# Layer-1 dense matmuls and the next tile's first transposes moved in among the interaction products, with the pack copies on the vector and scalar engines rescheduled to match

A Trainium2 kernel in raw Bass, reviewed for correctness before it was run.

## The reference

~~~python
import numpy as np
import jax
import jax.numpy as jnp
def _softmax(x, axis=-1):
    return jax.nn.softmax(x, axis=axis)
def _gelu(x):
    return jax.nn.gelu(x, approximate=True)
def _silu(x):
    return jax.nn.silu(x)
def _sigmoid(x):
    return jax.nn.sigmoid(x)
def _layernorm(x, axis=-1, eps=1e-05):
    m = jnp.mean(x, axis=axis, keepdims=True)
    v = jnp.var(x, axis=axis, keepdims=True)
    return (x - m) / jnp.sqrt(v + eps)
def _scatter_add(tgt, idx, src, axis=0):
    return tgt.at[idx].add(src)
def _segment_sum(src, seg, n):
    return jax.ops.segment_sum(src, seg, n)
kernel_name = 'mk_dlrm_tower_d1_rec_r8_2b502e'
def setup_inputs(seed: int=0):
    np.random.seed(seed)
    _w = jnp.asarray
    def _rec_inputs():
        import jax
        import jax.numpy as jnp
        _tk = jax.random.key(seed)
        ids = jnp.stack([jax.random.randint(jax.random.fold_in(_tk, 200 + f), (512,), 0, v, jnp.int32) for f, v in enumerate([12500, 12500, 1000, 125000, 1250, 12500, 1250, 12500, 1250, 12500, 1000, 12500, 1000, 1000, 1250, 1000, 1000, 12500, 1250, 12500, 1250, 1250, 1250, 1250, 1000, 1000])], axis=1)
        tbl_0 = 0.05 * jax.random.normal(jax.random.fold_in(_tk, 500 + 0), (12500, 128), jnp.float32)
        tbl_1 = 0.05 * jax.random.normal(jax.random.fold_in(_tk, 500 + 1), (12500, 128), jnp.float32)
        tbl_2 = 0.05 * jax.random.normal(jax.random.fold_in(_tk, 500 + 2), (1000, 128), jnp.float32)
        tbl_3 = 0.05 * jax.random.normal(jax.random.fold_in(_tk, 500 + 3), (125000, 128), jnp.float32)
        tbl_4 = 0.05 * jax.random.normal(jax.random.fold_in(_tk, 500 + 4), (1250, 128), jnp.float32)
        tbl_5 = 0.05 * jax.random.normal(jax.random.fold_in(_tk, 500 + 5), (12500, 128), jnp.float32)
        tbl_6 = 0.05 * jax.random.normal(jax.random.fold_in(_tk, 500 + 6), (1250, 128), jnp.float32)
        tbl_7 = 0.05 * jax.random.normal(jax.random.fold_in(_tk, 500 + 7), (12500, 128), jnp.float32)
        tbl_8 = 0.05 * jax.random.normal(jax.random.fold_in(_tk, 500 + 8), (1250, 128), jnp.float32)
        tbl_9 = 0.05 * jax.random.normal(jax.random.fold_in(_tk, 500 + 9), (12500, 128), jnp.float32)
        tbl_10 = 0.05 * jax.random.normal(jax.random.fold_in(_tk, 500 + 10), (1000, 128), jnp.float32)
        tbl_11 = 0.05 * jax.random.normal(jax.random.fold_in(_tk, 500 + 11), (12500, 128), jnp.float32)
        tbl_12 = 0.05 * jax.random.normal(jax.random.fold_in(_tk, 500 + 12), (1000, 128), jnp.float32)
        tbl_13 = 0.05 * jax.random.normal(jax.random.fold_in(_tk, 500 + 13), (1000, 128), jnp.float32)
        tbl_14 = 0.05 * jax.random.normal(jax.random.fold_in(_tk, 500 + 14), (1250, 128), jnp.float32)
        tbl_15 = 0.05 * jax.random.normal(jax.random.fold_in(_tk, 500 + 15), (1000, 128), jnp.float32)
        tbl_16 = 0.05 * jax.random.normal(jax.random.fold_in(_tk, 500 + 16), (1000, 128), jnp.float32)
        tbl_17 = 0.05 * jax.random.normal(jax.random.fold_in(_tk, 500 + 17), (12500, 128), jnp.float32)
        tbl_18 = 0.05 * jax.random.normal(jax.random.fold_in(_tk, 500 + 18), (1250, 128), jnp.float32)
        tbl_19 = 0.05 * jax.random.normal(jax.random.fold_in(_tk, 500 + 19), (12500, 128), jnp.float32)
        tbl_20 = 0.05 * jax.random.normal(jax.random.fold_in(_tk, 500 + 20), (1250, 128), jnp.float32)
        tbl_21 = 0.05 * jax.random.normal(jax.random.fold_in(_tk, 500 + 21), (1250, 128), jnp.float32)
        tbl_22 = 0.05 * jax.random.normal(jax.random.fold_in(_tk, 500 + 22), (1250, 128), jnp.float32)
        tbl_23 = 0.05 * jax.random.normal(jax.random.fold_in(_tk, 500 + 23), (1250, 128), jnp.float32)
        tbl_24 = 0.05 * jax.random.normal(jax.random.fold_in(_tk, 500 + 24), (1000, 128), jnp.float32)
        tbl_25 = 0.05 * jax.random.normal(jax.random.fold_in(_tk, 500 + 25), (1000, 128), jnp.float32)
        _rk = jax.random.fold_in(_tk, 7)
        r_dense_features = -0.000520686 + 1.00062 * jax.random.normal(jax.random.fold_in(_rk, 101), (512, 128), jnp.float32)
        W_top1 = 0.0405887 * jax.random.normal(jax.random.fold_in(_tk, 801), (607, 512), jnp.float32)
        W_top2 = 0.0441942 * jax.random.normal(jax.random.fold_in(_tk, 802), (512, 256), jnp.float32)
        W_top3 = 0.0625 * jax.random.normal(jax.random.fold_in(_tk, 803), (256, 1), jnp.float32)
        b_top1 = jnp.zeros((512,), jnp.float32)
        b_top2 = jnp.zeros((256,), jnp.float32)
        return (r_dense_features, ids, tbl_0, tbl_1, tbl_2, tbl_3, tbl_4, tbl_5, tbl_6, tbl_7, tbl_8, tbl_9, tbl_10, tbl_11, tbl_12, tbl_13, tbl_14, tbl_15, tbl_16, tbl_17, tbl_18, tbl_19, tbl_20, tbl_21, tbl_22, tbl_23, tbl_24, tbl_25, W_top1, b_top1, W_top2, b_top2, W_top3)
    r_dense_features, ids, tbl_0, tbl_1, tbl_2, tbl_3, tbl_4, tbl_5, tbl_6, tbl_7, tbl_8, tbl_9, tbl_10, tbl_11, tbl_12, tbl_13, tbl_14, tbl_15, tbl_16, tbl_17, tbl_18, tbl_19, tbl_20, tbl_21, tbl_22, tbl_23, tbl_24, tbl_25, W_top1, b_top1, W_top2, b_top2, W_top3 = _rec_inputs()
    def _L0_rec_setup():
        import jax, jax.numpy as jnp
        import numpy as np
        F = 26
        key = jax.random.key(seed)
        k1, k2 = jax.random.split(key)
        B, D = (2048, 128)
        dense_features = jax.random.normal(k1, (B, D), dtype=jnp.float32)
        sparse_features = jax.random.normal(k2, (B, F, D), dtype=jnp.float32)
        return {'dense_features': dense_features, 'sparse_features': sparse_features}
    _L0_rec_all = _L0_rec_setup()
    _L0_rec_in = {k: v for k, v in _L0_rec_all.items() if k in ()}
    del _L0_rec_all
    return {'r_dense_features': r_dense_features, 'ids': ids, 'tbl_0': tbl_0, 'tbl_1': tbl_1, 'tbl_2': tbl_2, 'tbl_3': tbl_3, 'tbl_4': tbl_4, 'tbl_5': tbl_5, 'tbl_6': tbl_6, 'tbl_7': tbl_7, 'tbl_8': tbl_8, 'tbl_9': tbl_9, 'tbl_10': tbl_10, 'tbl_11': tbl_11, 'tbl_12': tbl_12, 'tbl_13': tbl_13, 'tbl_14': tbl_14, 'tbl_15': tbl_15, 'tbl_16': tbl_16, 'tbl_17': tbl_17, 'tbl_18': tbl_18, 'tbl_19': tbl_19, 'tbl_20': tbl_20, 'tbl_21': tbl_21, 'tbl_22': tbl_22, 'tbl_23': tbl_23, 'tbl_24': tbl_24, 'tbl_25': tbl_25, 'W_top1': W_top1, 'b_top1': b_top1, 'W_top2': W_top2, 'b_top2': b_top2, 'W_top3': W_top3}
def reference(r_dense_features, ids, tbl_0, tbl_1, tbl_2, tbl_3, tbl_4, tbl_5, tbl_6, tbl_7, tbl_8, tbl_9, tbl_10, tbl_11, tbl_12, tbl_13, tbl_14, tbl_15, tbl_16, tbl_17, tbl_18, tbl_19, tbl_20, tbl_21, tbl_22, tbl_23, tbl_24, tbl_25, W_top1, b_top1, W_top2, b_top2, W_top3):
    import jax
    import jax.numpy as jnp
    def _L0_rec_ref(dense_features, sparse_features):
        import jax, jax.numpy as jnp
        import numpy as np
        F = 26
        B, D = dense_features.shape
        combined = jnp.concatenate((dense_features[:, None, :], sparse_features), axis=1)
        interactions = jnp.einsum('bfd,bgd->bfg', combined, combined)
        iu, ju = jnp.triu_indices(F + 1, k=1)
        interactions_flat = interactions[:, iu, ju]
        return jnp.concatenate((dense_features, interactions_flat), axis=1)
    e = jnp.stack([tbl_0[ids[:, 0]], tbl_1[ids[:, 1]], tbl_2[ids[:, 2]], tbl_3[ids[:, 3]], tbl_4[ids[:, 4]], tbl_5[ids[:, 5]], tbl_6[ids[:, 6]], tbl_7[ids[:, 7]], tbl_8[ids[:, 8]], tbl_9[ids[:, 9]], tbl_10[ids[:, 10]], tbl_11[ids[:, 11]], tbl_12[ids[:, 12]], tbl_13[ids[:, 13]], tbl_14[ids[:, 14]], tbl_15[ids[:, 15]], tbl_16[ids[:, 16]], tbl_17[ids[:, 17]], tbl_18[ids[:, 18]], tbl_19[ids[:, 19]], tbl_20[ids[:, 20]], tbl_21[ids[:, 21]], tbl_22[ids[:, 22]], tbl_23[ids[:, 23]], tbl_24[ids[:, 24]], tbl_25[ids[:, 25]]], axis=1)
    z = _L0_rec_ref(r_dense_features, e)
    z = z.reshape(z.shape[0], -1)
    h = jnp.concatenate([z, r_dense_features], axis=1)
    h = jnp.maximum(h @ W_top1 + b_top1, 0.0)
    h = jnp.maximum(h @ W_top2 + b_top2, 0.0)
    y = h @ W_top3
    return y
_drawn_inputs = setup_inputs
def setup_inputs(seed=0):
    import zlib
    import numpy as np
    out = dict(_drawn_inputs(seed))
    spreads = {'b_top1': (0.0, 0.1), 'b_top2': (0.0, 0.1)}
    factors = {}
    for name, (base, spread) in spreads.items():
        noise = np.random.default_rng([zlib.crc32(name.encode()), seed]).standard_normal(out[name].shape)
        drawn = base * np.exp(spread * noise) if base else spread * noise
        out[name] = jnp.asarray(drawn.astype(out[name].dtype))
    for name, factor in factors.items():
        out[name] = (out[name] * factor).astype(out[name].dtype)
    return out
~~~

## The kernel before

This version passed the check below.

~~~python
from contextlib import ExitStack
import numpy as np
import concourse.bass as bass
from concourse import mybir
F32 = mybir.dt.float32
F16 = mybir.dt.float16
BF16 = mybir.dt.bfloat16
I32 = mybir.dt.int32
ALU = mybir.AluOpType
ACT = mybir.ActivationFunctionType
P = 128
BATCH = 512
D = 128
TABLES = 26
SLOTS = TABLES + 1
SLOT_PITCH = 32
HID1, HID2 = 512, 256
TILES = BATCH // P
RESIDENT = 6
GATHERED = TABLES - RESIDENT
GROUP = 4
LOAD_GROUPS = [range(f, min(f + GROUP, GATHERED)) for f in range(0, GATHERED, GROUP)]
NG = len(LOAD_GROUPS)
ROWS_PER_PART = 8
MAX_RESIDENT_ROWS = 2048
KEPT = 3
QUADS = 4
MATMULS = P // QUADS
HALF = (SLOTS - 1) // 2
ROW_PITCH = 40
K_ROWS = 9
K_PAIRS = K_ROWS * HALF
K_TILES = SLOTS // K_ROWS
AFTER_DENSE, AFTER_PAIRS, AFTER_LAYER1, AFTER_LAYER2 = range(4)
FILL = [[[0], [1], [2], [3, 4]]] * (TILES - 2) + [[[0], [1], [2], []]]
LOOKUPS = [(0, 0, 4, 0), (1, 0, 4, 1), (2, 0, 4, 0), (3, 0, 3, 1), (4, 0, 3, 0), (5, 0, 2, 1),
           (5, 2, 3, 1), (3, 3, 4, 1), (4, 3, 4, 0), (5, 3, 4, 1)]
EARLY_GROUPS = {2: [0, 1, 2, 3], 3: [4]}
AT_END = {0: 6, 1: 7}
BEFORE_GROUP = {3: 8, 4: 9}
WARM_UP = 9
B1, B2, W3, ROW_ID = 0, HID1 // P, HID1 // P + HID2 // P, HID1 // P + 2 * (HID2 // P)
N_COLS = ROW_ID + ROWS_PER_PART
def build(nc, dense_t, ids, resident_ids, resident, gathered, w1_pairs, w1_dense, w2, columns, out):
    part_rows = resident[0].shape[0] // ROWS_PER_PART
    assert all(t.shape[0] == part_rows * ROWS_PER_PART <= MAX_RESIDENT_ROWS for t in resident)
    assert part_rows <= P
    with ExitStack() as ctx:
        def sb(name, shape, dt=F32):
            return ctx.enter_context(nc.sbuf_tensor(name, shape, dt))
        def sem(name):
            return ctx.enter_context(nc.semaphore(name))
        ids_sb = sb("ids_sb", [P, TILES, GATHERED], I32)
        emb = sb("emb", [P, 2, GATHERED, D])
        ident = sb("ident", [P, P])
        table = sb("table", [part_rows, RESIDENT, ROWS_PER_PART * D])
        rest = sb("rest", [part_rows, KEPT, ROWS_PER_PART * D])
        low = sb("low", [part_rows, KEPT, ROWS_PER_PART, D], BF16)
        ids_i = sb("ids_i", [part_rows, RESIDENT, BATCH], I32)
        ids_h = sb("ids_h", [part_rows, 2, BATCH], F16)
        mask = sb("mask", [part_rows, KEPT, ROWS_PER_PART, BATCH], BF16)
        known = sb("known", [D, 1 + RESIDENT, BATCH])
        xT = sb("xT", [D, 2, MATMULS, QUADS, SLOT_PITCH])
        inter_s = sb("inter_s", [P, SLOTS * (ROW_PITCH + 1) + 1])
        pairs_s = sb("pairs_s", [P, K_TILES, K_PAIRS])
        pairs = sb("pairs", [P, K_TILES, P])
        w1p_sb = sb("w1p_sb", [P, K_TILES, HID1])
        w1d_sb = sb("w1d_sb", [P, 2, HID1])
        w1_sum = sb("w1_sum", [P, HID1])
        w2_sb = sb("w2_sb", [P, HID1 // P, HID2])
        col_sb = sb("col_sb", [P, N_COLS])
        h1 = sb("h1", [P, HID1 // P, P])
        h2 = sb("h2", [P, HID2 // P, P])
        first = sb("first", [1, 2])
        y_row = sb("y_row", [1, BATCH])
        prod = ctx.enter_context(nc.psum_tensor("prod", [P, MATMULS, SLOT_PITCH], F32))
        half_bank = [prod[:, h * MATMULS // 2:(h + 1) * MATMULS // 2, :].rearrange("p j g -> p (j g)")
                     for h in range(2)]
        bank = [ctx.enter_context(nc.psum_tensor(f"bank{i}", [P, 512], F32)) for i in range(6)]
        t_bank = [bank[3], bank[4], bank[5], bank[0], bank[1]]
        pt_bank = [bank[2], half_bank[0], half_bank[1]]
        l1_bank = [bank[0], bank[1]]
        l2_bank = half_bank
        y_bank = bank[2]
        s_ids = sem("s_ids")
        s_idb = [sem(f"s_idb{r}") for r in range(RESIDENT)]
        s_table = [sem(f"s_table{r}") for r in range(RESIDENT)]
        s_dense = sem("s_dense")
        s_w1p = sem("s_w1p")
        s_w1d = sem("s_w1d")
        s_w2 = sem("s_w2")
        s_col = sem("s_col")
        s_gather = [[sem(f"s_gather{b}_{g}") for g in range(NG)] for b in range(2)]
        s_first = sem("s_first")
        s_zero = sem("s_zero")
        s_ident = sem("s_ident")
        s_pad = sem("s_pad")
        s_w1sum = sem("s_w1sum")
        s_idh = sem("s_idh")
        s_mask = sem("s_mask")
        s_rest = sem("s_rest")
        s_low = sem("s_low")
        s_look = sem("s_look")
        s_known = sem("s_known")
        s_tr = sem("s_tr")
        s_pack = [sem(f"s_pack{g}") for g in range(NG)]
        s_pack_end = sem("s_pack_end")
        s_pack_known = sem("s_pack_known")
        s_prod = sem("s_prod")
        s_blk = sem("s_blk")
        s_wrap = sem("s_wrap")
        s_pick_dve = sem("s_pick_dve")
        s_pick_act = sem("s_pick_act")
        s_ptr = sem("s_ptr")
        s_pair_dve = sem("s_pair_dve")
        s_pair_act = sem("s_pair_act")
        s_l1 = sem("s_l1")
        s_h1_act = sem("s_h1_act")
        s_h1_dve = sem("s_h1_dve")
        s_l2 = sem("s_l2")
        s_h2_act = sem("s_h2_act")
        s_h2_dve = sem("s_h2_dve")
        s_l3 = sem("s_l3")
        s_y = sem("s_y")
        s_out = sem("s_out")
        blocks = inter_s[:, 0:SLOTS * ROW_PITCH].rearrange("s (g f) -> s g f", f=ROW_PITCH)
        def upper_halves(words):
            return words.bitcast(BF16).rearrange("p (k d two) -> p k d two", k=ROWS_PER_PART, two=2)[:, :, :, 1]
        def by_row(words):
            return words.rearrange("p (k d) -> p k d", k=ROWS_PER_PART)
        def partners(k):
            first = (ROW_PITCH + 1) * K_ROWS * k + 1
            rows = inter_s[:, first:first + K_ROWS * (ROW_PITCH + 1)]
            return rows.rearrange("s (g f) -> s g f", g=K_ROWS)[:, :, 0:HALF]
        def picked(k):
            return pairs_s[:, k, :].rearrange("s (g f) -> s g f", g=K_ROWS)
        def slots(t, first, n):
            return xT[:, t % 2, :, :, first:first + n].rearrange("d j q f -> d q j f")
        def pack(t, g, half=None):
            n = len(LOAD_GROUPS[g])
            js = slice(0, MATMULS) if half is None else slice(half * MATMULS // 2, (half + 1) * MATMULS // 2)
            return (slots(t, 1 + RESIDENT + LOAD_GROUPS[g].start, n)[:, :, js, :],
                    t_bank[g][:, 0:n * P].rearrange("d (f q j) -> d q j f", f=n, q=QUADS)[:, :, js, :])
        def look_dst(n):
            _, first, end, b = LOOKUPS[n]
            return half_bank[b][:, 0:(end - first) * P]
        def lookups_for(t):
            return max(n + 1 for n, (_, first, end, _) in enumerate(LOOKUPS) if first <= t < end)
        def lookups_before(t):
            return RESIDENT + sum(t > u for u in AT_END) + (len(BEFORE_GROUP) if t == TILES - 1 else 0)
        block = ctx.enter_context(nc.Block())
        @block.sync
        def _(sp):
            sp.dma_start(ids_sb[:], ids.rearrange("(t s) f -> s t f", s=P)).then_inc(s_ids, 16)
            for r in range(RESIDENT):
                if r >= 1:
                    sp.dma_start(ids_i[:, r, :], resident_ids[r].partition_broadcast(part_rows)).then_inc(s_idb[r], 16)
                sp.dma_start(table[:, r, :], resident[r].rearrange("(p k) d -> p (k d)", k=ROWS_PER_PART)
                             ).then_inc(s_table[r], 16)
            sp.dma_start(known[:, 0, :], dense_t).then_inc(s_dense, 16)
            sp.dma_start(w1d_sb[:], w1_dense.rearrange("(c p) n -> p c n", p=P)).then_inc(s_w1d, 16)
            sp.dma_start(w1p_sb[0:K_PAIRS], w1_pairs.rearrange("(k p) n -> p k n", p=K_PAIRS)).then_inc(s_w1p, 16)
            sp.dma_start(w2_sb[:], w2.rearrange("(c p) n -> p c n", p=P)).then_inc(s_w2, 16)
            sp.wait_ge(s_y, TILES)
            sp.dma_start(out.rearrange("b o -> o b"), y_row[:]).then_inc(s_out, 16)
            sp.wait_ge(s_out, 16)
        @block.gpsimd
        def _(pool):
            nc.gpsimd.memset(ident[:], 0.0).then_inc(s_zero, 1)
            pool.wait_ge(s_zero, 1)
            nc.gpsimd.affine_select(out=ident[:], in_=ident[:], compare_op=ALU.not_equal, fill=1.0, base=0,
                                    pattern=[[-1, P]], channel_multiplier=1).then_inc(s_ident, 1)
            for b in range(2):
                nc.gpsimd.memset(xT[:, b, :, :, SLOTS:SLOT_PITCH], 0.0).then_inc(s_pad, 1)
            pool.wait_ge(s_ids, 16)
            for t in range(TILES):
                for g in range(NG):
                    if t >= 2:
                        pool.wait_ge(s_tr, NG * (t - 2) + g + 1)
                    for f in LOAD_GROUPS[g]:
                        nc.gpsimd.indirect_dma_start(
                            out=emb[:, t % 2, f, :], out_offset=None, in_=gathered[f],
                            in_offset=bass.IndirectOffsetOnAxis(ap=ids_sb[:, t, f:f + 1], axis=0),
                        ).then_inc(s_gather[t % 2][g], 16)
        @block.tensor
        def _(pe):
            def look_up(n):
                r, first, end, b = LOOKUPS[n]
                samples = slice(first * P, end * P)
                before = [m for m in range(n) if LOOKUPS[m][3] == b]
                if before:
                    pe.wait_ge(s_known, before[-1] + 1)
                pe.wait_ge(s_table[r], 16)
                for part in range(3):
                    if part == 1:
                        pe.wait_ge(s_rest, r + 1)
                    if part == 2:
                        pe.wait_ge(s_low, r + 1)
                    src = [upper_halves(table[:, r, :]), upper_halves(rest[:, r % KEPT, :]), low[:, r % KEPT]][part]
                    for k in range(ROWS_PER_PART):
                        if part == 0:
                            pe.wait_ge(s_mask, r * ROWS_PER_PART + k + 1)
                        mm = nc.tensor.matmul(look_dst(n), src[:, k, :], mask[:, r % KEPT, k, samples],
                                              start=(part == 0 and k == 0),
                                              stop=(part == 2 and k == ROWS_PER_PART - 1))
                mm.then_inc(s_look, 1)
            def turn(t, g):
                if t >= 1 and g in (3, 4):
                    pe.wait_ge((s_h1_act, s_h1_dve)[g - 3], t)
                pe.wait_ge(s_gather[t % 2][g], (t // 2 + 1) * 16 * len(LOAD_GROUPS[g]))
                for i, f in enumerate(LOAD_GROUPS[g]):
                    mm = nc.tensor.transpose(t_bank[g][:, i * P:(i + 1) * P],
                                             emb[:, t % 2, f, :], ident[:])
                mm.then_inc(s_tr, 1)
            def fill(t, place):
                for g in FILL[t][place] if t + 1 < TILES else ():
                    turn(t + 1, g)
            def interact(t):
                pe.wait_ge(s_pad, 2)
                pe.wait_ge(s_pack_known, t + 2)
                for g in range(NG):
                    pe.wait_ge(s_pack[g], t + 1)
                for i in range(MATMULS):
                    if i == MATMULS // 2:
                        pe.wait_ge(s_pack_end, t + 1)
                        pe.wait_ge(s_known, lookups_before(t))
                    for q in range(QUADS):
                        x = xT[:, t % 2, i, q, :]
                        mm = nc.tensor.matmul(prod[SLOT_PITCH * q:SLOT_PITCH * (q + 1), i, 0:SLOTS],
                                              x, x[:, 0:SLOTS], start=True, stop=True)
                mm.then_inc(s_prod, 1)
            def mlp(t):
                pe.wait_ge(s_w1sum, 1)
                pe.wait_ge(s_w1p, 16)
                def layer1(n, weights, x, last):
                    return nc.tensor.matmul(l1_bank[n // 2][:, (n % 2) * P:(n % 2 + 1) * P],
                                            weights[:, n * P:(n + 1) * P], x,
                                            start=(weights is w1_sum and n % 2 == 0), stop=last,
                                            skip_group_check=True)
                for n in range(HID1 // P):
                    layer1(n, w1_sum, known[:, 0, t * P:(t + 1) * P], False)
                fill(t, AFTER_DENSE)
                for k in range(K_TILES):
                    if k == K_TILES - 1:
                        pe.wait_ge(s_pick_dve, t + 1)
                    else:
                        pe.wait_ge(s_pick_act, t * 2 + k + 1)
                    if k == 0 and t >= 1:
                        pe.wait_ge(s_y, t)
                    nc.tensor.transpose(pt_bank[k][0:K_PAIRS, 0:P], pairs_s[:, k, :], ident[:]).then_inc(s_ptr, 1)
                    if k == 0:
                        fill(t, AFTER_PAIRS)
                pe.wait_ge(s_pair_act, t * 2 + 1)
                for n in range(HID1 // P):
                    layer1(n, w1p_sb[0:K_PAIRS, 0, :], pairs[0:K_PAIRS, 0, :], False)
                for n in range(HID1 // P):
                    for k in range(1, K_TILES):
                        if n == 0 and k == 1:
                            pe.wait_ge(s_pair_act, t * 2 + 2)
                        elif n == 0:
                            pe.wait_ge(s_pair_dve, t + 1)
                        mm = layer1(n, w1p_sb[0:K_PAIRS, k, :], pairs[0:K_PAIRS, k, :], k == K_TILES - 1)
                    if n % 2:
                        mm.then_inc(s_l1, 1)
                fill(t, AFTER_LAYER1)
                pe.wait_ge(s_w2, 16)
                for half in range(2):
                    pe.wait_ge((s_h1_act, s_h1_dve)[half], t + 1)
                    for m in range(HID2 // P):
                        for c in (2 * half, 2 * half + 1):
                            mm = nc.tensor.matmul(l2_bank[m][:, 0:P], w2_sb[:, c, m * P:(m + 1) * P], h1[:, c, :],
                                                  start=(c == 0), stop=(c == HID1 // P - 1))
                        if half == 1:
                            mm.then_inc(s_l2, 1)
                fill(t, AFTER_LAYER2)
                for m in range(HID2 // P):
                    pe.wait_ge((s_h2_act, s_h2_dve)[m], t + 1)
                    mm = nc.tensor.matmul(y_bank[0:1, 0:P], col_sb[:, W3 + m:W3 + m + 1], h2[:, m, :],
                                          start=(m == 0), stop=(m == HID2 // P - 1))
                mm.then_inc(s_l3, 1)
            pe.wait_ge(s_ident, 1)
            for _ in range(WARM_UP):
                nc.tensor.matmul(half_bank[1][:, 0:P], ident[:], ident[:], start=True, stop=True)
            for r in range(RESIDENT):
                look_up(r)
                for g in EARLY_GROUPS.get(r, ()):
                    turn(0, g)
            for t in range(TILES):
                interact(t)
                mlp(t)
                if t + 2 == TILES:
                    for g in range(3, NG):
                        look_up(BEFORE_GROUP[g])
                        turn(t + 1, g)
                elif t + 1 < TILES:
                    look_up(AT_END[t])
        @block.vector
        def _(dve):
            def pack_group(t, g):
                dve.wait_ge(s_tr, t * NG + g + 1)
                if t >= 2:
                    dve.wait_ge(s_prod, t - 1)
                if g < NG - 1:
                    nc.vector.tensor_copy(*pack(t, g)).then_inc(s_pack[g], 1)
                else:
                    nc.vector.tensor_copy(*pack(t, g, 0)).then_inc(s_pack[g], 1)
                    nc.vector.tensor_copy(*pack(t, g, 1)).then_inc(s_pack_end, 1)
            def fill(t, place):
                for g in FILL[t][place] if t + 1 < TILES else ():
                    if g % 2 == 0:
                        pack_group(t + 1, g)
            nc.vector.memset(first[:], 0.0).then_inc(s_first, 1)
            dve.wait_ge(s_col, 16)
            for r in range(RESIDENT):
                dve.wait_ge(s_idh, r + 1)
                if r >= KEPT:
                    dve.wait_ge(s_look, r - KEPT + 1)
                for k in range(ROWS_PER_PART):
                    nc.vector.tensor_scalar(mask[:, r % KEPT, k, :], ids_h[:, r % 2, :],
                                            col_sb[0:part_rows, ROW_ID + k:ROW_ID + k + 1], None,
                                            ALU.is_equal).then_inc(s_mask, 1)
                dve.wait_ge(s_table[r], 16)
                nc.vector.tensor_tensor(by_row(rest[:, r % KEPT, :]), by_row(table[:, r, :]),
                                        upper_halves(table[:, r, :]), ALU.subtract).then_inc(s_rest, 1)
                dve.wait_ge(s_rest, r + 1)
                nc.vector.tensor_tensor(low[:, r % KEPT], by_row(rest[:, r % KEPT, :]),
                                        upper_halves(rest[:, r % KEPT, :]), ALU.subtract).then_inc(s_low, 1)
            dve.wait_ge(s_w1d, 16)
            nc.vector.tensor_tensor(w1_sum[:], w1d_sb[:, 0, :], w1d_sb[:, 1, :], ALU.add).then_inc(s_w1sum, 1)
            for t in range(TILES):
                dve.wait_ge(s_prod, t + 1)
                if t >= 1:
                    dve.wait_ge(s_pick_act, t * 2)
                for rows in (slice(0, K_ROWS), slice(K_ROWS, SLOTS)):
                    nc.vector.transpose(blocks[:, rows, 0:MATMULS],
                                        prod[:, :, rows].rearrange("p j g -> p g j")).then_inc(s_blk, 1)
                dve.wait_ge(s_blk, 2 * t + 2)
                nc.vector.tensor_copy(blocks[:, SLOTS - HALF:SLOTS, SLOTS:SLOTS + HALF],
                                      blocks[:, SLOTS - HALF:SLOTS, 0:HALF]).then_inc(s_wrap, 1)
                dve.wait_ge(s_wrap, t + 1)
                nc.vector.tensor_copy(picked(2), partners(2)).then_inc(s_pick_dve, 1)
                fill(t, AFTER_DENSE)
                dve.wait_ge(s_ptr, t * K_TILES + 3)
                nc.vector.tensor_copy(pairs[0:K_PAIRS, 2, :], pt_bank[2][0:K_PAIRS, 0:P]).then_inc(s_pair_dve, 1)
                dve.wait_ge(s_l1, t * 2 + 2)
                for n in (2, 3):
                    last = nc.vector.tensor_scalar(h1[:, n, :], l1_bank[1][:, (n - 2) * P:(n - 1) * P],
                                                   col_sb[:, B1 + n:B1 + n + 1], 0.0, ALU.add, ALU.max)
                last.then_inc(s_h1_dve, 1)
                fill(t, AFTER_LAYER1)
                dve.wait_ge(s_l2, t * 2 + 2)
                nc.vector.tensor_scalar(h2[:, 1, :], l2_bank[1][:, 0:P], col_sb[:, B2 + 1:B2 + 2], 0.0,
                                        ALU.add, ALU.max).then_inc(s_h2_dve, 1)
                fill(t, AFTER_LAYER2)
                if t + 2 == TILES:
                    pack_group(t + 1, NG - 1)
        @block.scalar
        def _(act):
            def pack_group(t, g):
                act.wait_ge(s_tr, t * NG + g + 1)
                if t >= 2:
                    act.wait_ge(s_prod, t - 1)
                nc.scalar.copy(*pack(t, g)).then_inc(s_pack[g], 1)
            def fill(t, place):
                for g in FILL[t][place] if t + 1 < TILES else ():
                    if g % 2 == 1:
                        pack_group(t + 1, g)
            def pack_known(t, n):
                act.wait_ge(s_known, RESIDENT - 1 if t == 0 else lookups_for(t))
                if t >= 2:
                    act.wait_ge(s_prod, t - 1)
                nc.scalar.copy(slots(t, 0, n),
                               known[:, 0:n, t * P:(t + 1) * P].rearrange("d f (q j) -> d q j f", q=QUADS)
                               ).then_inc(s_pack_known, 1)
            def keep(n):
                r, first, end, _ = LOOKUPS[n]
                act.wait_ge(s_look, n + 1)
                nc.scalar.copy(known[:, 1 + r, first * P:end * P], look_dst(n)).then_inc(s_known, 1)
            act.dma_start(ids_i[:, 0, :], resident_ids[0].partition_broadcast(part_rows)).then_inc(s_idb[0], 16)
            act.dma_start(col_sb[:], columns).then_inc(s_col, 16)
            act.wait_ge(s_first, 1)
            nc.scalar.activation(first[0:1, 1:2], first[0:1, 0:1], ACT.Relu)
            for r in range(RESIDENT):
                act.wait_ge(s_idb[r], 16)
                if r >= 2:
                    act.wait_ge(s_mask, (r - 1) * ROWS_PER_PART)
                nc.scalar.copy(ids_h[:, r % 2, :], ids_i[:, r, :]).then_inc(s_idh, 1)
                if 2 <= r < RESIDENT - 1:
                    keep(r - 2)
            for r in range(RESIDENT - 3, RESIDENT - 1):
                for g in EARLY_GROUPS.get(r - 1, ()):
                    act.wait_ge(s_tr, g + 1)
                    nc.scalar.copy(*pack(0, g, 0 if g == NG - 1 else None)).then_inc(s_pack[g], 1)
                    if g == NG - 1:
                        nc.scalar.copy(*pack(0, g, 1)).then_inc(s_pack_end, 1)
                keep(r)
            act.wait_ge(s_dense, 16)
            pack_known(0, RESIDENT)
            act.wait_ge(s_look, RESIDENT)
            nc.scalar.copy(slots(0, RESIDENT, 1), look_dst(RESIDENT - 1)[:, 0:P].rearrange(
                "d (f q j) -> d q j f", f=1, q=QUADS)).then_inc(s_pack_known, 1)
            keep(RESIDENT - 1)
            for t in range(TILES):
                for k in (0, 1):
                    if k == 0:
                        act.wait_ge(s_blk, 2 * t + 1)
                    else:
                        act.wait_ge(s_wrap, t + 1)
                    nc.scalar.copy(picked(k), partners(k)).then_inc(s_pick_act, 1)
                    act.wait_ge(s_ptr, t * K_TILES + k + 1)
                    nc.scalar.copy(pairs[0:K_PAIRS, k, :], pt_bank[k][0:K_PAIRS, 0:P]).then_inc(s_pair_act, 1)
                fill(t, AFTER_PAIRS)
                act.wait_ge(s_l1, t * 2 + 1)
                for n in (0, 1):
                    last = nc.scalar.activation(h1[:, n, :], l1_bank[0][:, n * P:(n + 1) * P], ACT.Relu,
                                                bias=col_sb[:, B1 + n:B1 + n + 1])
                last.then_inc(s_h1_act, 1)
                if t + 2 < TILES:
                    pack_known(t + 1, 1 + RESIDENT)
                act.wait_ge(s_l2, t * 2 + 1)
                nc.scalar.activation(h2[:, 0, :], l2_bank[0][:, 0:P], ACT.Relu,
                                     bias=col_sb[:, B2:B2 + 1]).then_inc(s_h2_act, 1)
                fill(t, AFTER_LAYER2)
                act.wait_ge(s_l3, t + 1)
                nc.scalar.copy(y_row[0:1, t * P:(t + 1) * P], y_bank[0:1, 0:P]).then_inc(s_y, 1)
                if t + 2 == TILES:
                    keep(BEFORE_GROUP[3])
                    pack_group(t + 1, 3)
                    keep(BEFORE_GROUP[4])
                    pack_known(t + 1, 1 + RESIDENT)
                elif t + 1 < TILES:
                    keep(AT_END[t])
def kernel(**inputs):
    import concourse.bacc as bacc
    from concourse.bass_utils import run_bass_kernel_spmd
    tables = [np.asarray(inputs[f"tbl_{f}"]) for f in range(TABLES)]
    by_size = sorted(range(TABLES), key=lambda f: tables[f].shape[0])
    small = sorted(by_size[:RESIDENT])
    large = sorted(by_size[RESIDENT:])
    feature = [0] + [f + 1 for f in small + large]
    row_of = {}
    for a in range(SLOTS):
        for b in range(a + 1, SLOTS):
            row_of[a, b] = D + len(row_of)
    order = []
    for g in range(SLOTS):
        for k in range(1, HALF + 1):
            a, b = feature[g], feature[(g + k) % SLOTS]
            order.append(row_of[min(a, b), max(a, b)])
    w1 = np.asarray(inputs["W_top1"])
    last = w1.shape[0] - D
    ids = np.asarray(inputs["ids"])
    columns = [np.asarray(inputs[name]).reshape(-1, P).T for name in ("b_top1", "b_top2", "W_top3")]
    row_id = np.arange(P * ROWS_PER_PART, dtype=np.float32).reshape(P, ROWS_PER_PART)
    arrays = {
        "dense_t": np.asarray(inputs["r_dense_features"]).T,
        "ids": ids[:, large],
        "resident_ids": ids[:, small].T,
        **{f"tbl_{f}": tables[f] for f in range(TABLES)},
        "w1_pairs": w1[order],
        "w1_dense": np.concatenate([w1[:D], w1[last:]]),
        "w2": inputs["W_top2"],
        "columns": np.concatenate(columns + [row_id], axis=1),
    }
    nc = bacc.Bacc("TRN2", target_bir_lowering=False, num_devices=1)
    sent, aps = {}, {}
    for name, a in arrays.items():
        a = np.ascontiguousarray(a)
        sent[f"in_{name}"] = a
        aps[name] = nc.dram_tensor(f"in_{name}", a.shape, mybir.dt.from_np(a.dtype), kind="ExternalInput").ap()
    out = nc.dram_tensor("out_y", (BATCH, 1), F32, kind="ExternalOutput").ap()
    build(nc, aps["dense_t"], aps["ids"], aps["resident_ids"], [aps[f"tbl_{f}"] for f in small],
          [aps[f"tbl_{f}"] for f in large], aps["w1_pairs"], aps["w1_dense"], aps["w2"], aps["columns"], out)
    r = run_bass_kernel_spmd(nc, [sent], core_ids=[0])
    return r.results[0]["out_y"]
~~~

## The change

The tensor engine's many small interaction products are interleaved with work that does not depend on them: the dense part of layer 1 and the transposes of the next tile's first gathered group. A new fill place, `AMONG_PRODUCTS`, and the list `BETWEEN = [8, 17, 25]` say where this work goes. Group 0 is then transposed inside `interact(t)` and group 1 straight after it, so the vector and scalar engines can pack them earlier. The last filled tile keeps its old placement.

~~~diff
--- before.py
+++ after.py
@@ -30,10 +30,11 @@
 ROW_PITCH = 40
 K_ROWS = 9
 K_PAIRS = K_ROWS * HALF
 K_TILES = SLOTS // K_ROWS
-AFTER_DENSE, AFTER_PAIRS, AFTER_LAYER1, AFTER_LAYER2 = range(4)
-FILL = [[[0], [1], [2], [3, 4]]] * (TILES - 2) + [[[0], [1], [2], []]]
+AMONG_PRODUCTS, AFTER_DENSE, AFTER_PAIRS, AFTER_LAYER1, AFTER_LAYER2 = range(5)
+BETWEEN = [8, 17, 25]
+FILL = [[[0], [1], [], [2], [3, 4]]] * (TILES - 2) + [[[], [0], [1], [2], []]]
 LOOKUPS = [(0, 0, 4, 0), (1, 0, 4, 1), (2, 0, 4, 0), (3, 0, 3, 1), (4, 0, 3, 0), (5, 0, 2, 1),
            (5, 2, 3, 1), (3, 3, 4, 1), (4, 3, 4, 0), (5, 3, 4, 1)]
 EARLY_GROUPS = {2: [0, 1, 2, 3], 3: [4]}
 AT_END = {0: 6, 1: 7}
@@ -214,8 +215,20 @@
                 mm.then_inc(s_tr, 1)
             def fill(t, place):
                 for g in FILL[t][place] if t + 1 < TILES else ():
                     turn(t + 1, g)
+            def layer1(n, weights, x, last):
+                return nc.tensor.matmul(l1_bank[n // 2][:, (n % 2) * P:(n % 2 + 1) * P],
+                                        weights[:, n * P:(n + 1) * P], x,
+                                        start=(weights is w1_sum and n % 2 == 0), stop=last,
+                                        skip_group_check=True)
+            def between(t, place):
+                if place == 1:
+                    fill(t, AMONG_PRODUCTS)
+                pe.wait_ge(s_w1sum, 1)
+                for n in range(HID1 // P):
+                    if n // 2 == place // 2 and place != 1:
+                        layer1(n, w1_sum, known[:, 0, t * P:(t + 1) * P], False)
             def interact(t):
                 pe.wait_ge(s_pad, 2)
                 pe.wait_ge(s_pack_known, t + 2)
                 for g in range(NG):
@@ -223,23 +236,17 @@
                 for i in range(MATMULS):
                     if i == MATMULS // 2:
                         pe.wait_ge(s_pack_end, t + 1)
                         pe.wait_ge(s_known, lookups_before(t))
+                    if i in BETWEEN:
+                        between(t, BETWEEN.index(i))
                     for q in range(QUADS):
                         x = xT[:, t % 2, i, q, :]
                         mm = nc.tensor.matmul(prod[SLOT_PITCH * q:SLOT_PITCH * (q + 1), i, 0:SLOTS],
                                               x, x[:, 0:SLOTS], start=True, stop=True)
                 mm.then_inc(s_prod, 1)
             def mlp(t):
-                pe.wait_ge(s_w1sum, 1)
                 pe.wait_ge(s_w1p, 16)
-                def layer1(n, weights, x, last):
-                    return nc.tensor.matmul(l1_bank[n // 2][:, (n % 2) * P:(n % 2 + 1) * P],
-                                            weights[:, n * P:(n + 1) * P], x,
-                                            start=(weights is w1_sum and n % 2 == 0), stop=last,
-                                            skip_group_check=True)
-                for n in range(HID1 // P):
-                    layer1(n, w1_sum, known[:, 0, t * P:(t + 1) * P], False)
                 fill(t, AFTER_DENSE)
                 for k in range(K_TILES):
                     if k == K_TILES - 1:
                         pe.wait_ge(s_pick_dve, t + 1)
@@ -327,8 +334,9 @@
                                         upper_halves(rest[:, r % KEPT, :]), ALU.subtract).then_inc(s_low, 1)
             dve.wait_ge(s_w1d, 16)
             nc.vector.tensor_tensor(w1_sum[:], w1d_sb[:, 0, :], w1d_sb[:, 1, :], ALU.add).then_inc(s_w1sum, 1)
             for t in range(TILES):
+                fill(t, AMONG_PRODUCTS)
                 dve.wait_ge(s_prod, t + 1)
                 if t >= 1:
                     dve.wait_ge(s_pick_act, t * 2)
                 for rows in (slice(0, K_ROWS), slice(K_ROWS, SLOTS)):
@@ -400,8 +408,9 @@
             nc.scalar.copy(slots(0, RESIDENT, 1), look_dst(RESIDENT - 1)[:, 0:P].rearrange(
                 "d (f q j) -> d q j f", f=1, q=QUADS)).then_inc(s_pack_known, 1)
             keep(RESIDENT - 1)
             for t in range(TILES):
+                fill(t, AFTER_DENSE)
                 for k in (0, 1):
                     if k == 0:
                         act.wait_ge(s_blk, 2 * t + 1)
                     else:
~~~

## The check

The check is the build for the chip, then a run in the instruction-level simulator with its race detector on. The run must end, and the outputs must be finite and agree with the reference within bounds. The ways it can end:

A. it passes
B. a data race: two accesses to the same memory (SBUF, PSUM or DRAM) that nothing orders, a PSUM bank conflict among them
C. a semaphore race: a wait that different increments can meet, or an increment or clear that is not ordered with a wait and can change what the wait sees
D. deadlock or hang: instructions wait on each other for ever, whether the build finds the cycle, the simulator stops, or the run times out
E. NaN or inf turns up in an output or on the way
F. wrong values: finite, but they differ from the reference by more than the check allows
G. a read of memory that was never written or still holds another tile's data, or an access out of bounds
H. the build refuses the kernel: no space, an operand or instruction that the hardware rules do not allow, or a check of the builder such as low-precision accumulation
I. the chip stops the program with an error

## The review, before the run

The riskiest part is PSUM reuse, because the dense layer-1 matmuls now run before the products end, and their banks are also transpose banks.

**bank[0] (`l1_bank[0]`, `t_bank[3]`).** At i = 8, `between(t, 0)` selects n = 0, 1 and writes bank[0]. Its earlier user is `turn(t, 3)`, read out by the scalar engine's pack. `interact` opens with `pe.wait_ge(s_pack[g], t + 1)` for every g, so that read has ended. The tile t-1 activation read is closed by `mlp(t-1)`, which waits `s_h1_act` at t.

**bank[1] (`l1_bank[1]`, `t_bank[4]`).** This place deserves the least trust. Group 4 is packed in two halves, and `s_pack[4]` covers only the first. The n = 2, 3 matmuls come at i = 25, after `pe.wait_ge(s_pack_end, t + 1)` at i = 16, so the second half has also been read. At i = 8 this bank would have raced, but place 0 touches only bank[0].

**Selection.** Places 0, 1, 2 give n = {0, 1}, none, {2, 3}. Each n is issued once per tile. n = 0 and n = 2 carry `start`, and the other half-bank overwrites because its written bits are clear. Nothing else writes these banks until the pair matmuls accumulate. The products' `start=True` clears bits only in prod's two banks.

**bank[3].** `turn(t+1, 0)` at i = 17 overwrites it. Its last reader, pack(t, 0), is closed by `s_pack[0] >= t + 1`. Banks 4 and 5 are closed by the same opening waits.

**Operands of the early dense matmuls.** `known[:, 0, ...]` comes by DMA. The scalar engine waits `s_dense` before its first `s_pack_known` increment, and PE waits `s_pack_known >= t + 2` before i = 0. Concurrent `keep` writes go to index 1 + r, which is disjoint. `s_w1sum` is waited in `between` before every use.

**s_tr order.** Tiles 1 and 2 turn group 0 among the products, 1 after them, 2 after layer 1, and 3 and 4 after layer 2. Tile 3 keeps 0, 1, 2, then 3 and 4 at the end. Counts stay in group order. For t = 0 the vector engine waits for 6, met by five turns of tile 0 plus `turn(1, 0)`. The scalar engine waits for 7, met by `turn(1, 1)`.

**Deadlock.** The vector engine blocks in `fill(t, AMONG_PRODUCTS)` until i = 17. Everything PE needs before that point was issued earlier: `w1_sum` precedes the loop, and pack(t, 4) with `s_pack_end` ended the previous trip. The scalar engine blocks at the top of trip t until `turn(t+1, 1)`, which PE issues before any wait on `s_pick_act`. `s_known` (6 at t = 0, 7 at t = 1), `s_pack_known` and `s_y` were all raised before that block.

**xT reuse.** The early pack for tile 2 writes xT[0] after `dve.wait_ge(s_prod, t - 1)`, that is 1, so `interact(0)` has read it. Tile 1 writes xT[1], which `interact(0)` does not read. The scalar engine's group-1 pack has the same guard.

**Gathers.** `turn(2, 0)` waits 128 on `s_gather[0][0]`. Pool issues those four gathers after `s_tr >= 1`, so no wait spans two rounds. `turn(1, 0)` waits 64, with nothing before it.

**Semaphores with two incrementing engines.** `s_pack[0]` is raised by the scalar engine for tile 0 and by the vector engine afterwards. The second increment follows `turn(1, 0)`, which comes after PE's wait for the first. The other `s_pack` semaphores behave the same way.

**Fill coverage.** The vector engine takes 0, 2, 4 and the scalar engine takes 1, 3. Each turned group has one packer on tiles 1 to 3: groups 3 and 4 of tile 3 through the explicit calls, the rest through `fill`. `FILL` has three entries, and t = 3 is guarded.

**Names and numerics.** `layer1` is hoisted and still compares `weights is w1_sum`. The accumulation order per output is unchanged: dense, then pairs. Shapes and dtypes are untouched.

**Prod banks.** Reads by `keep`, the h2 activations and the vector transposes are ordered as before. The inserted work never touches those banks or bank[2].

Chances: A 93%, B 2%, C 1%, D 2%, E 0.3%, F 0.8%, G 0.3%, H 0.5%, I 0.1%.

Forecast: A

## The result

The version passed the check.

## An earlier try

An earlier version of this change failed with a data race:

~~~text
PsumBankConflict: PSUM bank conflict (core 0): PE WRITE(bank1) and the earlier DVE READ(bank1) both use PSUM bank 3, partitions 0-31, and nothing orders them: the earlier instruction is DVE instruction #74 and engine PE is only synchronized with DVE instructions through #73. Two engines may not access one 2048-byte PSUM bank within the same 32-partition quadrant at the same time, reads included and whether or not their bytes overlap (here partitions 0-127 on DVE and 0-127 on PE): the bank is one single-ported RAM per partition and the hardware does not arbitrate. On trn2 the NEFF runs to completion and NRT reports TRAINIUM_NC_ERROR_TYPE_PSUM_COLLISION (NRT_EXEC_COMPLETED_WITH_ERR, code 1004), a colliding read can return corrupted data and a colliding Activation or DVE write is mostly dropped; measured for every pairing of a PE write, an Activation read or write and a DVE read or write in one block, clean across quadrants and across banks. Order the two with a semaphore wait, or put them on different banks. (neuron-cc's scheduler fences such pairs, in a pass concourse does not run; Tile serializes the accesses to each PSUM bank.)
[cut]
~~~

From that version to this one:

~~~diff
--- before.py
+++ after.py
@@ -226,7 +226,7 @@
                     fill(t, AMONG_PRODUCTS)
                 pe.wait_ge(s_w1sum, 1)
                 for n in range(HID1 // P):
-                    if n % 2 == place // 2 and place != 1:
+                    if n // 2 == place // 2 and place != 1:
                         layer1(n, w1_sum, known[:, 0, t * P:(t + 1) * P], False)
             def interact(t):
                 pe.wait_ge(s_pad, 2)
~~~

## Which parts matter

Each of these was run through the same check:

- the change without its part at lines 233 to 241 (from `pe.wait_ge(s_w1sum, 1)`) of the kernel before: passed the check

## Why

**bank[1], where the earlier try failed.** bank[1] is both `l1_bank[1]` and `t_bank[4]`. From tile 1 on, the vector engine packs group 4 out of it in two copies. The first raises `s_pack[4]`, the second raises `s_pack_end`. At the head of `interact`, `pe.wait_ge(s_pack[g], t + 1)` covers only the first copy. `pe.wait_ge(s_pack_end, t + 1)` stands at i = 16.

The earlier try chose its matmuls with `n % 2 == place // 2`, which at i = 8 gives n = 0 and n = 2. Since `l1_bank[n // 2]` picks the bank, n = 2 wrote bank[1] before the wait at i = 16.

The tool's numbers fit tile 1. The vector engine's memset is 1, six table rounds of ten instructions reach 61, and `w1_sum` is 62. In trip 0 come the group 0 pack (63), two transposes (64, 65), the wrap copy (66), `picked(2)` (67), the pair copy (68), two h1 (69, 70), the group 2 pack (71), h2 (72), then the halves of group 4 (73, 74). "Only synchronized ... through #73" is the `s_pack[4]` wait. #74 is the second half.

Tile 0 would have escaped. There the scalar engine packs both halves before it raises `s_pack_known`, and PE waits for that before i = 0.

The bytes also clash. n = 2 writes columns 0 to 127, the first feature of group 4, and the second half still has j = 16 to 31 of that feature to read. The accumulation itself is not at stake, because n = 2 with `start` still comes before n = 3 in either order.

With `n // 2 == place // 2`, place 0 takes n = 0, 1 (bank[0]) and place 2 takes n = 2, 3 (bank[1], at i = 25, after the wait). That one line separates the failing run from the passing one.

**Accumulation held open longer.** The dense partial sums now sit in bank[0] and bank[1] from i = 8 and i = 25 until the pair matmuls add to them. For tiles 1 to 3, `turn` for groups 3 and 4, the only other PE writer there, comes after layer 2 (through `FILL` for tiles 1 and 2, through the calls after `mlp(t)` for tile 3), and it waits on `s_h1_act` or `s_h1_dve` first. Group 0 among the products uses bank[3], group 1 bank[4], group 2 bank[5]. Moving group 3 or 4 of tile t + 1 in among the products of tile t would stop PE at that wait, because `s_h1_act` and `s_h1_dve` reach t + 1 only after layer 1 of tile t, which PE issues later; without the wait a transpose would land in these banks (not run).

**The dense loop in `mlp`.** With lines 233 to 241 left as they were, the dense matmuls are issued twice per tile, and the check still passes. The second n = 0 and n = 2 carry `start`, so the sums begin again and nothing is counted double. Correctness therefore does not depend on removing the old loop. The full version, which has only the early matmuls, shows that these are enough alone.

**Waiting order.** On trips 0 and 1, PE issues `turn(t + 1, 0)` at i = 17, and the vector engine waits for it before it waits on `s_prod`. On the same trips PE issues `turn(t + 1, 1)` before it waits on `s_pick_act`, and the scalar engine waits for that turn before its first pick. Each turn comes earlier in PE's order than PE's waits for what the waiter issues after it, so no cycle closes through these two waits. Had PE turned group 1 only after the `s_pick_act` wait, both would stop (not run).

**Not settled.** No run isolates the new fill places, the values in `BETWEEN` or the `s_w1sum` wait. Whether the kernel became faster is not shown.

## On a chip

The pass leaves open how the kernel behaves on silicon, since no chip run is shown. The page "PSUM — Partial Sum Buffer" of the Trainium skill supports two things this change leans on: engines must be ordered per bank and quadrant, which the semaphores in the code do, and a `start` matmul clears the written bits of the whole bank, so n = 1 and n = 3 overwrite. Agreement of the chip's fp32 matmul numerics with the simulator rests on nothing shown.

## The review in hindsight

The forecast was right. The deciding step was to name bank[1] as the place deserving least trust and to see that "`s_pack[4]` covers only the first" half, then to check that n = 2, 3 come at i = 25, behind the `s_pack_end` wait at i = 16. Its remark "At i = 8 this bank would have raced, but place 0 touches only bank[0]" describes the earlier try's failure exactly.

One sentence is loose. "The other `s_pack` semaphores behave the same way" closes a paragraph about semaphores raised by two engines, but `s_pack[1]` and `s_pack[3]` are raised by the scalar engine on every tile. Only groups 0, 2 and 4 change hands after tile 0. The conclusion does not suffer.

## What to carry to other kernels

When matmuls are moved earlier, list every earlier access by another engine to each PSUM bank they write and find the wait that covers each; where a drain is split into two copies with two semaphores, a wait on the first copy's semaphore leaves the second copy uncovered. Compute which indices a selection expression picks at each place and map them to banks, because here `n % 2` wrote bank[1] ahead of the wait that covers its last reader and `n // 2` did not. Work a later tile as well as the first: here tile 0 was ordered by a different semaphore, `s_pack_known`, and the conflict counts out to tile 1.
